# A change to a kernel

A Trainium2 kernel in raw Bass. Each change is traced through the code before it is run; then its result is given, and at the end why.

## The inputs

From the reference program:

~~~python
kernel_name = 'mk_seq_postln_d1_jaxref_r8_73ab13'
~~~

The reference program's inputs, by name, type and shape:

~~~text
L0_attn_x: float32 [2, 1024, 256]
L0_attn_qkv: float32 [256, 768]
L0_attn_o_proj: float32 [256, 256]
L0_attn_gamma: float32 [256]
L0_attn_beta: float32 [256]
L0_ffn_wq: float32 [256, 2048]
L0_ffn_bq: float32 [2048]
L0_ffn_wk: float32 [256, 2048]
L0_ffn_bk: float32 [2048]
L0_ffn_wv: float32 [256, 2048]
L0_ffn_bv: float32 [2048]
L0_ffn_wo: float32 [2048, 256]
L0_ffn_bo: float32 [256]
L0_ffn_ln1_w: float32 [256]
L0_ffn_ln1_b: float32 [256]
L0_ffn_ln2_w: float32 [256]
L0_ffn_ln2_b: float32 [256]
L0_ffn_w_gate: float32 [256, 4]
L0_ffn_we1: float32 [4, 256, 256]
L0_ffn_be1: float32 [4, 256]
L0_ffn_we2: float32 [4, 256, 256]
L0_ffn_be2: float32 [4, 256]
~~~

## The kernel

This version passes the check below. Parts that the changes do not touch are left out, as marked.

~~~python
from contextlib import ExitStack
import numpy as np
import concourse.bass as bass
from concourse import mybir
F32 = mybir.dt.float32
F32R = mybir.dt.float32r
BF16 = mybir.dt.bfloat16
ALU = mybir.AluOpType
ACT = mybir.ActivationFunctionType
AX = mybir.AxisListType
P = 128
BATCH, T, D = 2, 1024, 256
NT = T // P
KD = D // P
HEADS, HD = 16, 128
PAIRS = HEADS // 2
EXPERTS, INNER = 4, 256
EPS = 1e-5
CH = 512
NC = T // CH
TC = CH // P
# ... lines 22 to 27 left out
LAST = UNITS - 1
# ... lines 29 to 39 left out
def same_rows_before(u):
    if u in (2, 4):
# ... lines 42 to 48 stand in the diff
def by_blocks(u):
    return u in TURNED
# ... lines 51 to 56 left out
TAIL = ((0, 1), (2,), (3,))
# ... lines 58 to 60 left out
    def __init__(self, sem, order, step=1):
        self.sem, self.step, self.signalled = sem, step, 0
        self.place = {key: n for n, key in enumerate(order)}
    def at(self, *key):
        return (self.place[key] + 1) * self.step
# ... lines 66 to 71 left out
        self.sem, self.n = sem, 0
# ... lines 73 to 75 left out
def build(nc, A):
    with ExitStack() as ctx:
        def sb(name, shape, dt=F32):
            return ctx.enter_context(nc.sbuf_tensor(name, shape, dt))
# ... lines 80 to 114 left out
        values = sb("values", [P, 2, NT, D])
# ... lines 116 to 122 stand in the diff
        prob_b = sb("prob_b", [P, 2, T])
# ... lines 124 to 139 left out
        wo_lo = sb("wo_lo", [P, 2, D], F32R)
# ... lines 141 to 148 stand in the diff
        recip = sb("recip", [P, NC, TC])
# ... lines 150 to 173 left out
        v_groups = [(s, g) for s in range(VALUES) for g in range(4)]
        jobs = [(job, c) for job in range(END_JOB + BATCH) for c in range(NC)][:-1]
        ln_tiles = [(job, c, k) for job in range(LN_JOBS) for c in range(NC) for k in range(KD)]
        later = [key for key in ln_tiles if key[0] >= 1]
# ... lines 178 to 184 stand in the diff
        bo_ld = sem("bo_ld")
# ... lines 186 to 211 left out
        ln_mm = event("ln_mm", ln_tiles)
# ... lines 213 to 215 left out
        hT_lo_pool = event("hT_lo_pool", later)
# ... lines 217 to 251 left out
        pT_cleared = sem("pT_cleared")
        t_copied = event("t_copied", t_groups)
        turn_done = event("turn_done", [(u, i) for u in TURNED for i in range(NT)])
        exchanged = [event(f"exchanged_{part}", [(u,) for u in TURNED], 4 * 16) for part in range(3)]
        first_mm = event("first_mm", first4)
        pv_mm = event("pv_mm", outs2)
# ... lines 258 to 303 left out
        def score_range(i):
            if i < 4:
                return slice(i * CH, i * CH + (i + 1) * P)
            width = (i + 1) * P // 2
            middle = i % 2 * 2 * CH + CH
            return slice(middle - width, middle + width)
        all_scores = ps_s[:, :, :].rearrange("p a n -> p (a n)")
        def probs(i):
            if i < 4:
# ... lines 313 to 321 stand in the diff
            out = m_bank("pv", u, c)
# ... lines 323 to 328 stand in the diff
            return slice(TC * c, TC * (c + 1))
# ... lines 330 to 363 left out
        def _(pe):
            freed = {"gate": gate_got, "sums": gate_out, "pv": o_lo, "pvs": acc_done, "wo": acc_done, "mid": gelu_done}
            last_use = [None] * 4
            recent = [0, 1]
# ... lines 368 to 416 left out
            def half_transpose(g):
                pe.wait_ge(const_done, 3)
                for k in range(KD):
# ... lines 420 to 426 left out
                    else:
                        last.then_inc(ln_mm.sem, ln_mm.up(0, 0, k))
            def ln_transpose(job, c):
                ready = rows_event(job)
                for k in range(KD):
# ... lines 432 to 438 left out
                    last.then_inc(ln_mm.sem, ln_mm.up(job, c, k))
# ... lines 440 to 444 left out
            def project_half(x, g):
                cols = slice(g * CH // 2, (g + 1) * CH // 2)
                pe.wait_ge(fold_lo[3], 1)
                for k in range(KD):
# ... lines 449 to 452 left out
                    part = slice(x * P, (x + 1) * P)
# ... lines 454 to 457 left out
            def project_q(u, x):
                j, c = QK_JC[x]
                out = take_bank("q", u, x)
                cols = slice(c * CH, (c + 1) * CH)
                if u < 2:
                    if x % 2 == 0 and u:
                        await_hT(u, c)
                    for k in range(KD):
                        if x % 2 == 0 and not u:
                            pe.wait_ge(hT_lo_dve.sem, hT_lo_dve.at(0, c, k))
                        part = slice(j * P, (j + 1) * P)
# ... lines 469 to 480 left out
            def project_v(s, g):
# ... lines 482 to 499 left out
            def scores(u, i):
# ... lines 501 to 512 left out
                for first, key, width in pieces:
                    out = all_scores[:, first:first + width]
                    keys = slice(key, key + width)
# ... lines 516 to 519 left out
                    else:
# ... lines 521 to 526 stand in the diff
                    m = t_mm.place[u, i, j]
# ... lines 528 to 531 left out
                    for k in range(size):
                        part = slice((4 * j + k) * P, (4 * j + k + 1) * P)
                        last = pe.transpose(t_bank(u, i, j)[:, k * P:(k + 1) * P], probs(i)[:, part], ident[:, :])
                    last.then_inc(t_mm.sem, t_mm.up(u, i, j))
                    last_use[2 + m % 2] = ("turn", u, i, j)
            def first_outputs(u, c, g):
                out = take_bank("pvs", u, c, g)
                pe.wait_ge(v_copied.sem, v_copied.at(u, 2 * c + g))
                for t in range(2):
                    i = 4 * c + 2 * g + t
# ... lines 542 to 549 stand in the diff
                s, h = values_of(u) % 2, half_of(u)
# ... lines 551 to 554 left out
                for j in range(tiles):
# ... lines 556 to 564 stand in the diff
                s, h, off = values_of(u) % 2, half_of(u), max(0, j - TC * c) * Q4
                out = by_quarter(m_bank("pv", u, c))[:, :, off:P]
                probs_ = moved[c].rearrange("p (g j n) -> p g j n", g=4, n=P)[:, :, j, off:P]
                return pe.matmul(out, values[:, s, j, h * HD:(h + 1) * HD], probs_, start=j == 0, stop=last)
            def early_outputs(u):
                take_bank("pv", u, 0)
                pe.wait_ge(v_copied.sem, v_copied.at(values_of(u), 1))
                pe.wait_ge(exchanged[0].sem, exchanged[0].at(u))
                for j in range(TC):
                    last = block_product(u, 0, j, j == TC - 1)
                last.then_inc(pv_mm.sem, pv_mm.up(u, 0))
            def far_outputs(u, k):
                if k == 0:
                    take_bank("pv", u, 1)
                    pe.wait_ge(exchanged[1].sem, exchanged[1].at(u))
                for j in (2 * k, 2 * k + 1):
                    block_product(u, 1, j, False)
            def near_outputs(u):
                pe.wait_ge(v_copied.sem, v_copied.at(values_of(u), 3))
                pe.wait_ge(exchanged[2].sem, exchanged[2].at(u))
                for j in range(TC, NT):
                    last = block_product(u, 1, j, j == NT - 1)
                last.then_inc(pv_mm.sem, pv_mm.up(u, 1))
            def out_project(u, c, g):
# ... lines 589 to 604 left out
            def gate_products(b, c):
# ... lines 606 to 614 left out
            def gate_logits(b, c):
                out = take_bank("gate", b, c)
                pe.wait_ge(gate_out.sem, gate_out.at(b, c))
                for t in range(TC):
                    last = pe.transpose(out[:, 2 * t * EXPERTS:2 * (t + 1) * EXPERTS], gate_st[:, t * P:(t + 1) * P],
                                        ident[0:2 * EXPERTS, 0:2 * EXPERTS])
                last.then_inc(gate_mm.sem, gate_mm.up(b, c))
            def expert_in(b, u):
# ... lines 623 to 627 left out
                for i in range(2):
                    out = take_bank("mid", b, 2 * u + i)
                    part = slice(i * P, (i + 1) * P)
# ... lines 631 to 783 left out
            def head(u):
# ... lines 785 to 803 left out
                out_project(u - 1, 1, 1)
                project_q(n, 3)
                early_outputs(u)
                project_v(v_next, 2 * half_of(u) + 1)
                scores(n, 2)
                scores(n, 3)
# ... lines 810 to 896 stand in the diff
                expert_out(0, 0, 0)
                expert_out(0, 0, 1)
                out_project(LAST, 1, 0)
                out_project(LAST, 1, 1)
                expert_out(0, 1, 0)
                ln_transpose(5, 0)
# ... lines 903 to 950 left out
                end_tile(2, 3)
# ... lines 952 to 960 stand in the diff
            def load_weights():
# ... lines 962 to 966 left out
            def high_bias_row():
                act.wait_ge(bv_added.sem, bv_added.at(PAIRS - 1, 1))
# ... lines 969 to 972 left out
            def gate_rows(b, c):
                act.wait_ge(gate_sums.sem, gate_sums.at(b, c))
                if b or c:
                    act.wait_ge(gate_mm.sem, gate_mm.at(b, 0) if c else gate_mm.at(b - 1, 1))
                else:
                    act.wait_ge(rope_done.sem, rope_done.at(LAST, 3))
                act.activation(gate_st[:, :], m_bank("sums", b, c)[0:2 * EXPERTS, :],
                               ACT.Copy).then_inc(gate_out.sem, gate_out.up(b, c))
# ... lines 981 to 984 left out
            def half_affine(g):
                if g == 0:
                    act.wait_ge(vec_ld, 16)
                cols = slice(g * CH // 2, (g + 1) * CH // 2)
                for k in range(KD):
                    if g == 0:
                        act.wait_ge(half_mm, k + 1)
                    else:
                        act.wait_ge(ln_mm.sem, ln_mm.at(0, 0, k))
# ... lines 994 to 1002 left out
            def ln_affine(job, c):
                m, b = LN_VECTORS[job], job % 2
                for k in range(KD):
                    act.wait_ge(ln_mm.sem, ln_mm.at(job, c, k))
# ... lines 1007 to 1020 left out
            def ln_rows(job, c):
                b = job % 2
                before = (job, 0) if c else (job - 1, 1)
                act.wait_ge(ln_mm.sem, ln_mm.at(*before, KD - 1))
# ... lines 1025 to 1066 left out
            def add_bias(u, x):
# ... lines 1068 to 1079 left out
            def high_qk(u, x):
                j, c = QK_JC[x]
                act.wait_ge(rope_done.sem, rope_done.at(u, x))
                act.activation(qk_hi[:, u % 2, j, c * CH:(c + 1) * CH], qc[:, ring3(u, x), :],
                               ACT.Copy).then_inc(qk_hi_done.sem, qk_hi_done.up(u, x))
            def copy_values(s, g):
                act.wait_ge(v_mm.sem, v_mm.at(s, g))
                act.activation(flat(values[:, s % 2, 2 * g:2 * g + 2, :]), m_bank("v", s, g),
                               ACT.Copy).then_inc(v_copied.sem, v_copied.up(s, g))
# ... lines 1089 to 1106 left out
            def exponent(u, i):
# ... lines 1108 to 1114 left out
                elif before[0] >= 0:
                    act.wait_ge(t_mm.sem, t_mm.at(*before, len(TG[before[1]]) - 1))
                to, scores_ = probs(i), all_scores[:, score_range(i)]
                if by_blocks(u):
                    to = to.rearrange("p (j g k) -> p j k g", g=4, k=Q4)
                    scores_ = scores_.rearrange("p (j k g) -> p j k g", g=4, k=Q4)
                act.activation(to, scores_, ACT.Exp, bias=nmax[:, u % 2, i:i + 1], scale=-1.0,
                               accum_out=rsum[:, u % 2, i:i + 1]).then_inc(exp_done.sem, exp_done.up(u, i))
# ... lines 1123 to 1130 stand in the diff
                act.wait_ge(pv_mm.sem, pv_mm.at(u, c))
                if u > 2 or c:
                    before = (u, 0) if c else (u - 1, 1)
                    act.wait_ge(wo_mm.sem, wo_mm.at(*before, 1))
                act.activation(o_cols(oT_hi, u), o_bank(u, c), ACT.Copy).then_inc(o_hi.sem, o_hi.up(u, c))
            def high_expert(m, e):
# ... lines 1137 to 1143 stand in the diff
            def gelu_mid(b, n):
# ... lines 1145 to 1151 left out
            def high_mid(b, n):
                u = n // 2
                act.wait_ge(gelu_done.sem, gelu_done.at(b, n))
                if (b, u) == LAST_EXPERT:
                    act.wait_ge(pv_mm.sem, pv_mm.at(LAST, 1))
# ... lines 1157 to 1164 left out
            def gate_exps(b, n):
                act.wait_ge(gate_in.sem, gate_in.at(b, n))
                if n == 0:
                    act.activation(prob4[:, :, :], logit[:, :, :], ACT.Exp).then_inc(gate_exp.sem, gate_exp.up(b, 0))
                else:
                    act.activation(e21[:, :, :], g1[:, :, :], ACT.Exp).then_inc(gate_exp.sem, gate_exp.up(b, 1))
# ... lines 1171 to 1288 left out
            def head(u):
# ... lines 1290 to 1315 left out
                high_o(u, 0)
                exponent(n, 1)
                high_qk(n, 2)
                copy_values(v_next, 2 * half_of(u) + 1)
                exponent(n, 2)
# ... lines 1321 to 1419 stand in the diff
                high_mid(0, 4)
# ... lines 1421 to 1483 left out
                high_mid(1, 15)
# ... lines 1485 to 1491 stand in the diff
        def _(dve):
            for j in range(1, TC):
                ins = dve.memset(pT[:, TC + j, 0:j * P], 0.0)
            ins.then_inc(pT_cleared, 1)
# ... lines 1496 to 1498 left out
            def low_fold(m):
                dve.wait_ge(fold_hi[m], 1)
                hi, lo = (wo_hi, wo_lo) if m == 3 else (wv_hi, wv_lo)
                dve.scalar_tensor_tensor(flat(lo[:, :, :]), m_bank("fold", m), S1_SCALE if m == 3 else 1.0,
                                         flat(hi[:, :, :]).bitcast(F32), ALU.mult, ALU.subtract).then_inc(fold_lo[m], 1)
            def half_stats(g):
                dve.wait_ge(x_ld[0, 0, g], 16)
                tiles = (2 * g, 2 * g + 1)
                for t in tiles:
# ... lines 1508 to 1513 left out
                part = slice(2 * g, 2 * g + 2)
# ... lines 1515 to 1527 left out
            def half_split(g):
                cols = slice(g * CH // 2, (g + 1) * CH // 2)
                for k in range(KD):
                    if g == 0:
                        dve.wait_ge(half_f, k + 1)
                        dve.tensor_copy(hT_hi[:, 0, k, cols], hf[:, k, cols]).then_inc(half_hi, 1)
# ... lines 1534 to 1546 left out
            def ln_stats(job, c):
# ... lines 1548 to 1571 left out
            def tail_stats(g):
# ... lines 1573 to 1585 left out
                dve.tensor_scalar(var[:, 1, 0, part], mv[:, 1, part, 1], EPS, None, ALU.add).then_inc(tail_var[g], 1)
# ... lines 1587 to 1597 left out
            def ln_apply(job, c):
# ... lines 1599 to 1608 left out
                else:
                    if job or c:
                        before = (job, 0) if c else (job - 1, 1)
                        dve.wait_ge(ln_mm.sem, ln_mm.at(*before, KD - 1))
# ... lines 1613 to 1615 left out
            def split_first(c):
                cols = slice(c * CH, (c + 1) * CH)
# ... lines 1618 to 1621 left out
            def low_first(u, x):
                j, c = QK_JC[x]
                cols = slice(c * CH, (c + 1) * CH)
# ... lines 1625 to 1627 left out
            def rotate(u, x):
# ... lines 1629 to 1656 left out
            def add_bias_row():
                dve.wait_ge(bob_mm, 1)
                dve.wait_ge(bo_ld, 16)
                dve.tensor_tensor(bob[:, 0, :], m_bank("bob")[:, 0:D], bo[:, :], ALU.add).then_inc(bob_done, 1)
            def row_max(u, i):
                dve.wait_ge(s_mm.sem, s_mm.at(u, i))
                s = all_scores[:, score_range(i)]
                dve.tensor_tensor_reduce(s, s, causal[:, T - (i + 1) * P:T], -1.0, ABOVE_ALL, ALU.add, ALU.min,
                                         accum_out=nmax[:, u % 2, i:i + 1]).then_inc(max_done.sem, max_done.up(u, i))
# ... lines 1666 to 1677 stand in the diff
                blocks = probs(i).rearrange("p (j g k) -> p j g k", g=4, k=Q4)
                dve.transpose(out=to, in_=blocks).then_inc(turn_done.sem, turn_done.up(u, i))
            def low_o(u, c):
                dve.wait_ge(o_hi.sem, o_hi.at(u, c))
                dve.tensor_tensor(o_cols(oT_lo, u), o_bank(u, c), o_cols(oT_hi, u).bitcast(F32),
                                  ALU.subtract).then_inc(o_lo.sem, o_lo.up(u, c))
            def invert(u, c):
                dve.wait_ge(exp_done.sem, exp_done.at(u, TC * c + TC - 1))
                dve.reciprocal(rinv[:, u % 2, tiles_of(c)], rsum[:, u % 2, tiles_of(c)]).then_inc(
                    rinv_done.sem, rinv_done.up(u, c))
            def accumulate(u, c, g):
# ... lines 1689 to 1709 left out
            def gate_copy(b, c):
                dve.wait_ge(gate_mm.sem, gate_mm.at(b, c))
                both = m_bank("gate", b, c)[:, 0:2 * TC * EXPERTS]
                dve.tensor_reduce(logit[:, tiles_of(c), :], both.rearrange("p (t h e) -> p t e h", h=2, e=EXPERTS), AX.X,
                                  ALU.add).then_inc(gate_got.sem, gate_got.up(b, c))
# ... lines 1715 to 1782 left out
            def start():
# ... lines 1784 to 1806 left out
                ln_apply(1, 0)
                invert(0, 0)
                accumulate(0, 0, 0)
                row_max(0, 5)
                accumulate(0, 0, 1)
                ln_apply(1, 1)
                ln_stats(2, 0)
                row_max(0, 6)
                scale_vectors()
                row_max(0, 7)
                low_first(1, 0)
                low_first(1, 1)
                low_qk_weights(0, 0)
                invert(0, 1)
                accumulate(0, 1, 0)
                ln_apply(2, 0)
# ... lines 1823 to 1873 left out
            def head(u):
# ... lines 1875 to 1916 left out
                accumulate(u, 0, 0)
                if by_blocks(n):
                    turn_probs(n, 2)
                accumulate(u, 0, 1)
                if by_blocks(n):
                    turn_probs(n, 3)
# ... lines 1923 to 1986 stand in the diff
                ln_stats(5, 0)
                ln_apply(5, 0)
                low_o(LAST, 1)
                accumulate(LAST, 1, 0)
                accumulate(LAST, 1, 1)
                ln_stats(5, 1)
# ... lines 1993 to 2042 left out
                tail_stats(2)
# ... lines 2044 to 2050 stand in the diff
        def _(pool):
# ... lines 2052 to 2066 left out
            def ln_power(job, c):
# ... lines 2068 to 2076 left out
            def half_power(g):
                part = slice(2 * g, 2 * g + 2)
# ... lines 2079 to 2087 left out
            def tail_power(g):
                pool.wait_ge(tail_var[g], 1)
                pool.wait_ge(rows_end.sem, rows_end.at(END_JOB, 1, TC - 1))
                part = slice(TAIL[g][0], TAIL[g][-1] + 1)
                pool.tensor_tensor(rstd[:, 1, 0, part], var[:, 1, 0, part], minus_half[:, 0:len(TAIL[g])],
                                   ALU.pow).then_inc(tail_rstd[g], 1)
            def ln_low(job, c):
                b, cols = job % 2, slice(c * CH, (c + 1) * CH)
                for k in range(KD):
                    pool.wait_ge(hT_hi_act.sem, hT_hi_act.at(job, c, k))
                    pool.tensor_tensor(hT_lo[:, b, k, cols], hf[:, k, :], hT_hi[:, b, k, cols].bitcast(F32),
                                       ALU.subtract).then_inc(hT_lo_pool.sem, hT_lo_pool.up(job, c, k))
# ... lines 2100 to 2107 left out
            def turn(u, x):
# ... lines 2109 to 2118 left out
            def low_qk(u, x):
                j, c = QK_JC[x]
                cols = slice(c * CH, (c + 1) * CH)
                pool.wait_ge(qk_hi_done.sem, qk_hi_done.at(u, x))
                pool.tensor_tensor(qk_lo[:, u % 2, j, cols], qc[:, ring3(u, x), :], qk_hi[:, u % 2, j, cols].bitcast(F32),
                                   ALU.subtract).then_inc(qk_lo_done.sem, qk_lo_done.up(u, x))
            def low_expert(m, e):
                pool.wait_ge(we_hi.sem, we_hi.at(m, e))
                pool.tensor_tensor(we_dst(m, e, 1), wst[:, e % 2, :], we_dst(m, e, 0).bitcast(F32),
                                   ALU.subtract).then_inc(we_lo.sem, we_lo.up(m, e))
            def add_row(b, c):
                if b == 0 and c == 0:
                    pool.wait_ge(bob_done, 1)
                pool.wait_ge(acc_done.sem, acc_done.at(unit_of(PAIRS - 1, b, 1), c, 1))
                x = acc[:, b, tiles_of(c), :]
                pool.tensor_tensor(x, x, bob[:, :, :].to_broadcast([P, TC, D]),
                                   ALU.add).then_inc(bob_added.sem, bob_added.up(b, c))
# ... lines 2136 to 2153 left out
            def low_mid(b, n):
                pool.wait_ge(mid_hi_done.sem, mid_hi_done.at(b, n))
                u = n // 2
                pool.tensor_tensor(mid_part(1, u, n % 2), gelu[:, n % 2, :], mid_part(0, u, n % 2).bitcast(F32),
                                   ALU.subtract).then_inc(mid_lo_done.sem, mid_lo_done.up(b, n))
            def low_last(g):
                b, u = LAST_EXPERT
                cols = slice(g * CH // 2, (g + 1) * CH // 2)
# ... lines 2162 to 2208 left out
            def head(u):
# ... lines 2210 to 2214 left out
                low_qk(n, 1)
                turn(n, 2)
                turn(n, 3)
                low_qk(n, 2)
                low_qk(n, 3)
                if r == 0:
# ... lines 2221 to 2267 stand in the diff
                low_mid(0, 4)
                low_mid(0, 5)
                low_mid(0, 6)
                ln_low(5, 0)
                low_mid(0, 7)
                low_mid(0, 8)
# ... lines 2274 to 2300 left out
                low_mid(1, 12)
                low_mid(1, 13)
                ln_power(7, 0)
                low_last(0)
                low_last(1)
                tail_power(0)
# ... lines 2307 to 2313 stand in the diff
        def _(sp):
            def load_x(b, c):
                for g in range(2):
                    part = slice(TC * c + 2 * g, TC * c + 2 * g + 2)
                    sp.dma_start(acc[:, b, part, :], A["x_tiles"][b, c, :, 2 * g:2 * g + 2, :]).then_inc(x_ld[b, c, g], 16)
            def load_half(g):
                part = slice(2 * g, 2 * g + 2)
                sp.dma_start(acc[:, 0, part, :], A["x_tiles"][0, 0, :, part, :]).then_inc(x_ld[0, 0, g], 16)
# ... lines 2322 to 2342 left out
            def exchange(u, part):
                c = 0 if part == 0 else 1
                if part < 2:
                    sp.wait_ge(turn_done.sem, turn_done.at(u, TC * c + TC - 1))
                    sp.wait_ge(pv_mm.sem, pv_mm.at(u - 1, c))
                source, to = (x.rearrange("p (g j n) -> p g j n", g=4, n=P) for x in (turned[c], moved[c]))
                tiles = tiles_of(1) if part == 2 else tiles_of(0)
                for g in range(4):
                    sp.dma_start(to[:, g, tiles, :], source[g * Q4:(g + 1) * Q4, :, tiles, :]).then_inc(
                        exchanged[part].sem, 16)
# ... lines 2353 to 2358 left out
            def load_x1(b, c):
                sp.wait_ge(spilled[b, c], 16)
                if b == 0:
                    sp.wait_ge(rope_done.sem, rope_done.at(LAST, 3))
                else:
                    sp.wait_ge(x1_added.sem, x1_added.at(0, c))
                sp.dma_start(flat(x1_back[:, tiles_of(c), :]), spill[b, c]).then_inc(x1_ld[b, c], 16)
            def load_expert(m, e):
                n = we_hi.place[m, e]
                if n >= 2:
                    sp.wait_ge(we_lo.sem, n - 1)
                else:
                    sp.wait_ge(wqk_lo_done.sem, wqk_lo_done.at(PAIRS - 1, 1))
                    sp.wait_ge(wv_lo_done.sem, wv_lo_done.at(PAIRS - 1))
                sp.dma_start(wst[:, e % 2, :], A["expert_1" if m == 1 else "expert_2"][e]).then_inc(
                    we_ld[e % 2].sem, we_ld[e % 2].up(m, e))
            def load_be2():
                sp.wait_ge(qk_lo_done.sem, qk_lo_done.at(LAST, 3))
                sp.dma_start(flat(be2), A["L0_ffn_be2"].rearrange("e n -> (e n)").partition_broadcast(P)).then_inc(be2_ld, 16)
# ... lines 2378 to 2383 left out
            def store_tail(g):
                b, c = LAST_EXPERT[0], NC - 1
                first, end = TAIL[g][0], TAIL[g][-1] + 1
                sp.wait_ge(tail_rows_done[g], 1)
                sp.dma_start(dram_rows(A["out"], b, c)[:, first:end, :],
                             out_st[:, TC * c + first:TC * c + end, :]).then_inc(tail_stored, 16)
# ... lines 2390 to 2418 left out
            def head(u):
# ... lines 2420 to 2430 left out
                exchange(u, 1)
                exchange(u, 2)
# ... lines 2433 to 2449 stand in the diff
                store(0, 1)
                store(1, 0)
                store_tail(0)
                store_tail(1)
# ... lines 2454 to 2460 stand in the diff
_COLUMNS = ["L0_attn_gamma", "L0_ffn_ln1_w", "L0_ffn_ln2_w", "L0_attn_beta", "L0_ffn_ln1_b", "L0_ffn_ln2_b",
# ... lines 2462 to 2498 left out
~~~

## The check

Each version is built for the chip and then run in the instruction-level simulator with its race detector on. The run must end, and the outputs must be finite and agree with the reference within bounds. A version can fail by a data race, a semaphore race, a deadlock, NaN or inf, wrong values, a read of memory that it has not written, or a refusal by the build. The simulator fills memory that was never written with NaN and refuses most reads of bytes that still belong to an earlier tile. The race detector takes semaphore waits and drains, with what follows from them, as order. Queue order serves between TensorE's matmuls and transposes, except in the row-tile case below; on another engine it does not order a compute instruction's write after an earlier compute instruction's read, whatever the distance. It also counts as data races, when nothing orders them, two engines on one PSUM bank and 32-partition quadrant, reads included; two matmuls from different row tiles of one tiling mode into one bank and quadrant; and two Pool instructions in which different Q7 cores both read or both write the same 16 partitions, the cores being counted from each operand's start partition. A wait on an engine's compute instruction covers its earlier compute instructions. Most reads of SBUF or PSUM bytes last written under another tensor's name are refused, padding included.

## Change 1, to the kernel above

~~~diff
--- before.py
+++ after.py
@@ -42,7 +42,7 @@
         return None
     return u - 1 if u % 2 else u - 3
 VALUES = values_of(LAST) + 1
-TURNED = range(3, LAST - 2)
+TURNED = range(3, LAST)
 Q4 = 32
 QK_JC = ((0, 0), (1, 0), (0, 1), (1, 1))
 TG = [[i + 1] if i < 4 else [4, i - 3] for i in range(NT)]
@@ -116,7 +116,8 @@
         pT = sb("pT", [P, NT, CH])
         we2 = sb("we2", [P, 2, EXPERTS * CH], F32R)
         mids_ = sb("mids", [P, 2, 2, CH], F32R)
-        early_pT = sb("early_pT", [P, TC, CH])
+        early_pT = mids_[:, :, :, :].rearrange("p a b n -> p (a b) n").bitcast(F32)
+        turn0 = sb("turn0", [P, TC * CH])
         oT_hi = sb("oT_hi", [P, CH], F32R)
         oT_lo = sb("oT_lo", [P, CH], F32R)
         prob_s = sb("prob_s", [P, 10 * P])
@@ -141,8 +142,8 @@
         shared_ln = sb("shared_ln", [P, TC * CH])
         rows = shared_ln[:, 0:TC * D].rearrange("p (t d) -> p t d", d=D)
         hf = shared_ln[:, TC * D:TC * CH].rearrange("p (k n) -> p k n", n=CH)
-        turned = (shared_ln[:, :], pT[:, :, :].rearrange("p j n -> p (j n)"))
-        moved = tuple(x.rearrange("p j n -> p (j n)") for x in (early_pT[:, :, :], we2[:, :, :].bitcast(F32)))
+        turned = (turn0[:, :], pT[:, :, :].rearrange("p j n -> p (j n)"))
+        moved = tuple(x.rearrange("p j n -> p (j n)") for x in (early_pT, we2[:, :, :].bitcast(F32)))
         stats = sb("stats", [P, NC, TC, 6])
         mv = sb("mv", [P, NC, TC, 2])
         var = sb("var", [P, NC, 2, TC])
@@ -178,7 +179,7 @@
         pair_halves = [(p, h) for p in range(PAIRS) for h in range(2)]
         chunks = [(b, c) for b in range(BATCH) for c in range(NC)]
         mids = [(b, n) for b in range(BATCH) for n in range(16)]
-        we_pieces = [(m, e) for m in (2, 1) for e in range(EXPERTS)]
+        we_pieces = [(m, e) for m in (1, 2) for e in range(EXPERTS)]
         const_done = sem("const_done")
         nothing_done = sem("nothing_done")
         x_ld = {(b, c, g): sem(f"x_ld_{b}{c}{g}") for b, c in chunks for g in range(2)}
@@ -313,9 +314,6 @@
                 first = (0, 1, 3, 6)[i] * P
                 return prob_s[:, first:first + (i + 1) * P]
             return prob_b[:, i % 2, 0:(i + 1) * P]
-        def transposed(i, j):
-            first = 4 * j + (4 if i < 4 else 0)
-            return slice(first, first + TG[i][j]), slice(i % 4 * P, (i % 4 + 1) * P)
         def by_quarter(x):
             return x.rearrange("p (g q) -> p g q", g=4)
         def o_bank(u, c):
@@ -323,6 +321,8 @@
             return out.rearrange("p (g i q) -> p i g q", g=4, i=TC) if by_blocks(u) else out
         def o_cols(x, u):
             return x[:, :].rearrange("p (i g q) -> p i g q", g=4, i=TC) if by_blocks(u) else x[:, :]
+        def pT_of(u, c):
+            return turn0[:, :].rearrange("p (j n) -> p j n", n=CH) if (u, c) == (LAST, 0) else pT[:, TC * (1 - c):, :]
         def t_bank(u, i, j):
             return ps_t[:, t_mm.place[u, i, j] % 2, :]
         def tiles_of(c):
@@ -521,6 +521,8 @@
                         last = product(out, (qk_hi[:, s, 0, tile], qk_lo[:, s, 0, tile]),
                                        (qk_hi[:, s, 1, keys], qk_lo[:, s, 1, keys]), True, True)
                 last.then_inc(s_mm.sem, s_mm.up(u, i))
+            def two_banks():
+                recent[:] = [n for n in recent if n < 2]
             def transposes(u, i):
                 pe.wait_ge(exp_done.sem, exp_done.at(u, i))
                 for j, size in enumerate(TG[i]):
@@ -542,8 +544,7 @@
                     pe.wait_ge(t_copied.sem, t_copied.at(u, i, len(TG[i]) - 1))
                     cols = slice(i % 4 * P, (i % 4 + 1) * P)
                     for j in range(i + 1):
-                        slot = j + (4 if c == 0 else 0)
-                        last = pe.matmul(out[:, t * D:(t + 1) * D], pT[:, slot, cols], values[:, u, j, :], start=j == 0,
+                        last = pe.matmul(out[:, t * D:(t + 1) * D], pT_of(u, c)[:, j, cols], values[:, u, j, :], start=j == 0,
                                          stop=j == i)
                 last.then_inc(first_mm.sem, first_mm.up(u, c, g))
             def outputs(u, c):
@@ -556,9 +557,8 @@
                     if c == 1 and j == TC:
                         pe.wait_ge(t_copied.sem, t_copied.at(u, 7, 1))
                     off = max(0, j - TC * c) * P
-                    slot = j + (4 if c == 0 else 0)
                     vals = slice(h * HD, (h + 1) * HD)
-                    last = pe.matmul(out[:, off:CH], values[:, s, j, vals], pT[:, slot, off:CH], start=j == 0,
+                    last = pe.matmul(out[:, off:CH], values[:, s, j, vals], pT_of(u, c)[:, j, off:CH], start=j == 0,
                                      stop=j == tiles - 1)
                 last.then_inc(pv_mm.sem, pv_mm.up(u, c))
             def block_product(u, c, j, last):
@@ -810,87 +810,54 @@
                 out_project(u, 0, 0)
                 out_project(u, 0, 1)
             def ends():
-                far_outputs(TURNED[-1], 0)
-                far_outputs(TURNED[-1], 1)
-                near_outputs(TURNED[-1])
-                scores(LAST - 2, 4)
-                transposes(LAST - 2, 0)
-                transposes(LAST - 2, 1)
-                project_q(LAST - 1, 0)
-                project_q(LAST - 1, 1)
-                scores(LAST - 2, 5)
-                transposes(LAST - 2, 2)
-                out_project(LAST - 3, 1, 0)
-                transposes(LAST - 2, 3)
-                scores(LAST - 2, 6)
-                out_project(LAST - 3, 1, 1)
-                project_q(LAST - 1, 2)
-                outputs(LAST - 2, 0)
-                transposes(LAST - 2, 4)
-                project_q(LAST - 1, 3)
-                scores(LAST - 2, 7)
-                transposes(LAST - 2, 5)
-                out_project(LAST - 2, 0, 0)
-                project_v(VALUES - 1, 2)
-                transposes(LAST - 2, 6)
-                scores(LAST - 1, 0)
+                project_q(LAST, 0)
+                project_q(LAST, 1)
+                scores(LAST - 1, 4)
+                far_outputs(LAST - 2, 0)
+                scores(LAST - 1, 5)
+                far_outputs(LAST - 2, 1)
                 bias_row()
-                scores(LAST - 1, 1)
-                out_project(LAST - 2, 0, 1)
-                scores(LAST - 1, 2)
-                transposes(LAST - 2, 7)
-                project_v(VALUES - 1, 3)
-                outputs(LAST - 2, 1)
-                transposes(LAST - 1, 0)
-                project_q(LAST, 0)
-                scores(LAST - 1, 3)
-                transposes(LAST - 1, 1)
-                scores(LAST - 1, 4)
+                scores(LAST - 1, 6)
+                near_outputs(LAST - 2)
+                scores(LAST - 1, 7)
                 out_project(LAST - 2, 1, 0)
-                project_q(LAST, 1)
-                transposes(LAST - 1, 2)
+                scores(LAST, 0)
+                project_q(LAST, 2)
+                scores(LAST, 1)
                 out_project(LAST - 2, 1, 1)
-                scores(LAST - 1, 5)
-                transposes(LAST - 1, 3)
-                scores(LAST - 1, 6)
-                project_q(LAST, 2)
-                outputs(LAST - 1, 0)
-                transposes(LAST - 1, 4)
-                scores(LAST - 1, 7)
-                transposes(LAST - 1, 5)
                 project_q(LAST, 3)
-                transposes(LAST - 1, 6)
-                scores(LAST, 0)
-                ln_transpose(4, 0)
-                scores(LAST, 1)
-                transposes(LAST - 1, 7)
+                early_outputs(LAST - 1)
+                scores(LAST, 2)
+                scores(LAST, 3)
                 out_project(LAST - 1, 0, 0)
-                scores(LAST, 2)
                 out_project(LAST - 1, 0, 1)
-                ln_transpose(4, 1)
-                scores(LAST, 3)
-                outputs(LAST - 1, 1)
+                two_banks()
                 transposes(LAST, 0)
                 transposes(LAST, 1)
                 scores(LAST, 4)
+                transposes(LAST, 2)
+                far_outputs(LAST - 1, 0)
+                scores(LAST, 5)
+                far_outputs(LAST - 1, 1)
+                transposes(LAST, 3)
+                near_outputs(LAST - 1)
+                scores(LAST, 6)
+                transposes(LAST, 4)
+                out_project(LAST - 1, 1, 0)
+                out_project(LAST - 1, 1, 1)
+                ln_transpose(4, 0)
+                scores(LAST, 7)
+                outputs(LAST, 0)
+                ln_transpose(4, 1)
                 gate_products(0, 0)
-                transposes(LAST, 2)
-                out_project(LAST - 1, 1, 0)
-                scores(LAST, 5)
-                transposes(LAST, 3)
                 gate_logits(0, 0)
-                scores(LAST, 6)
-                out_project(LAST - 1, 1, 1)
-                outputs(LAST, 0)
-                transposes(LAST, 4)
-                gate_products(0, 1)
-                scores(LAST, 7)
                 transposes(LAST, 5)
-                gate_logits(0, 1)
                 out_project(LAST, 0, 0)
                 out_project(LAST, 0, 1)
+                gate_products(0, 1)
                 transposes(LAST, 6)
                 expert_in(0, 0)
+                gate_logits(0, 1)
                 transposes(LAST, 7)
                 expert_in(0, 1)
                 outputs(LAST, 1)
@@ -952,9 +919,8 @@
                 end_tile(3, 3)
             start()
             recent[:0] = [2, 3]
-            for u in TURNED:
+            for u in TURNED[:-1]:
                 head(u)
-            recent[:] = [n for n in recent if n < 2]
             ends()
         @block.scalar
         def _(act):
@@ -1123,8 +1089,11 @@
             def copy_p(u, i):
                 for j, size in enumerate(TG[i]):
                     act.wait_ge(t_mm.sem, t_mm.at(u, i, j))
-                    slots, cols = transposed(i, j)
-                    act.activation(pT[:, slots, cols],
+                    to, cols = pT_of(u, i // TC)[:, TC * j:TC * j + size, :], slice(i % TC * P, (i % TC + 1) * P)
+                    if (u, j) == (LAST, 0) and i % TC == 0:
+                        for part in ((0,), (1, 2))[i // TC]:
+                            act.wait_ge(exchanged[part].sem, exchanged[part].at(u - 1))
+                    act.activation(to[:, :, cols],
                                    t_bank(u, i, j)[:, 0:size * P].rearrange("p (j q) -> p j q", q=P),
                                    ACT.Copy).then_inc(t_copied.sem, t_copied.up(u, i, j))
             def high_o(u, c):
@@ -1137,7 +1106,7 @@
                 act.wait_ge(we_ld[e % 2].sem, we_ld[e % 2].at(m, e))
                 if e == 0:
                     if m == 2:
-                        act.wait_ge(pv_mm.sem, pv_mm.at(LAST - 2, 1))
+                        act.wait_ge(pv_mm.sem, pv_mm.at(LAST - 1, 1))
                     else:
                         act.wait_ge(s_mm.sem, s_mm.at(LAST - 1, NT - 1))
                 act.activation(we_dst(m, e, 0), wst[:, e % 2, :], ACT.Copy).then_inc(we_hi.sem, we_hi.up(m, e))
@@ -1321,99 +1290,63 @@
                 high_qk(n, 3)
                 exponent(n, 3)
             def ends():
-                high_o(TURNED[-1], 1)
-                copy_p(LAST - 2, 0)
-                copy_p(LAST - 2, 1)
-                exponent(LAST - 2, 4)
-                add_bias(LAST - 1, 0)
-                add_bias(LAST - 1, 1)
-                copy_p(LAST - 2, 2)
                 high_gates()
-                exponent(LAST - 2, 5)
-                copy_p(LAST - 2, 3)
                 high_bias_row()
-                add_bias(LAST - 1, 2)
-                high_qk(LAST - 1, 0)
-                high_o(LAST - 2, 0)
-                high_qk(LAST - 1, 1)
-                copy_p(LAST - 2, 4)
-                add_bias(LAST - 1, 3)
-                exponent(LAST - 2, 6)
-                copy_p(LAST - 2, 5)
-                exponent(LAST - 2, 7)
-                copy_values(VALUES - 1, 2)
-                copy_p(LAST - 2, 6)
-                exponent(LAST - 1, 0)
-                copy_p(LAST - 2, 7)
-                high_qk(LAST - 1, 2)
-                copy_values(VALUES - 1, 3)
-                high_qk(LAST - 1, 3)
-                exponent(LAST - 1, 1)
-                copy_p(LAST - 1, 0)
+                add_bias(LAST, 0)
+                add_bias(LAST, 1)
+                exponent(LAST - 1, 4)
+                high_qk(LAST, 0)
+                exponent(LAST - 1, 5)
+                high_qk(LAST, 1)
                 high_o(LAST - 2, 1)
-                exponent(LAST - 1, 2)
-                add_bias(LAST, 0)
-                high_expert(2, 0)
-                copy_p(LAST - 1, 1)
-                exponent(LAST - 1, 3)
-                add_bias(LAST, 1)
-                copy_p(LAST - 1, 2)
-                exponent(LAST - 1, 4)
-                high_expert(2, 1)
-                copy_p(LAST - 1, 3)
-                exponent(LAST - 1, 5)
-                high_qk(LAST, 0)
+                exponent(LAST - 1, 6)
+                exponent(LAST - 1, 7)
                 add_bias(LAST, 2)
+                exponent(LAST, 0)
+                add_bias(LAST, 3)
                 high_o(LAST - 1, 0)
-                copy_p(LAST - 1, 4)
-                high_qk(LAST, 1)
-                exponent(LAST - 1, 6)
-                copy_p(LAST - 1, 5)
-                exponent(LAST - 1, 7)
-                add_bias(LAST, 3)
-                copy_p(LAST - 1, 6)
+                exponent(LAST, 1)
                 high_qk(LAST, 2)
-                ln_affine(4, 0)
-                copy_p(LAST - 1, 7)
-                ln_affine(4, 1)
-                exponent(LAST, 0)
-                exponent(LAST, 1)
                 exponent(LAST, 2)
                 high_qk(LAST, 3)
                 exponent(LAST, 3)
                 copy_p(LAST, 0)
-                high_o(LAST - 1, 1)
-                high_expert(2, 2)
                 copy_p(LAST, 1)
                 exponent(LAST, 4)
-                high_expert(2, 3)
-                gate_rows(0, 0)
+                high_expert(1, 0)
                 copy_p(LAST, 2)
                 copy_p(LAST, 3)
                 exponent(LAST, 5)
-                high_expert(1, 0)
+                high_o(LAST - 1, 1)
+                high_expert(1, 1)
+                exponent(LAST, 6)
+                copy_p(LAST, 4)
+                ln_affine(4, 0)
                 high_o(LAST, 0)
-                copy_p(LAST, 4)
-                gate_rows(0, 1)
-                exponent(LAST, 6)
+                ln_affine(4, 1)
+                gate_rows(0, 0)
+                high_expert(1, 2)
                 copy_p(LAST, 5)
                 exponent(LAST, 7)
-                high_expert(1, 1)
+                high_expert(1, 3)
+                gate_rows(0, 1)
+                gate_exps(0, 0)
                 copy_p(LAST, 6)
-                gate_exps(0, 0)
+                high_expert(2, 0)
                 gelu_mid(0, 0)
                 high_mid(0, 0)
                 gelu_mid(0, 1)
                 copy_p(LAST, 7)
                 gelu_mid(0, 2)
-                high_expert(1, 2)
+                high_expert(2, 1)
                 high_mid(0, 1)
                 gate_exps(0, 1)
                 gelu_mid(0, 3)
                 high_mid(0, 2)
-                high_expert(1, 3)
+                high_expert(2, 2)
                 high_o(LAST, 1)
                 high_mid(0, 3)
+                high_expert(2, 3)
                 ln_rows(5, 0)
                 ln_affine(5, 0)
                 gelu_mid(0, 4)
@@ -1485,7 +1418,7 @@
                 end_rows(1, 0)
                 tail_rows()
             start()
-            for u in TURNED:
+            for u in TURNED[:-1]:
                 head(u)
             ends()
         @block.vector
@@ -1666,12 +1599,9 @@
             def turn_probs(u, i):
                 c = i // TC
                 dve.wait_ge(exp_done.sem, exp_done.at(u, i))
-                if (u, i) == (TURNED[0], 0):
-                    dve.wait_ge(ln_mm.sem, ln_mm.at(3, 1, KD - 1))
-                    dve.wait_ge(hT_lo_pool.sem, hT_lo_pool.at(3, 1, KD - 1))
-                elif (u, i) == (TURNED[0], TC):
+                if (u, i) == (TURNED[0], TC):
                     dve.wait_ge(pv_mm.sem, pv_mm.at(u - 1, 1))
-                elif i % TC == 0:
+                elif u > TURNED[0] and i % TC == 0:
                     for part in ((0,), (1, 2))[c]:
                         dve.wait_ge(exchanged[part].sem, exchanged[part].at(u - 1))
                 to = turned[c].rearrange("p (g j i q) -> p j i g q", g=4, i=TC, q=Q4)[:, 0:i + 1, i % TC, :, :]
@@ -1923,64 +1853,48 @@
                 invert(u, 1)
             dve.wait_ge(const_done, 1)
             def ends():
-                low_o(TURNED[-1], 1)
-                invert(LAST - 2, 0)
-                row_max(LAST - 2, 4)
-                rotate(LAST - 1, 0)
-                row_max(LAST - 2, 5)
-                rotate(LAST - 1, 1)
-                accumulate(LAST - 3, 1, 0)
-                accumulate(LAST - 3, 1, 1)
-                row_max(LAST - 2, 6)
-                rotate(LAST - 1, 2)
-                low_o(LAST - 2, 0)
-                rotate(LAST - 1, 3)
-                row_max(LAST - 2, 7)
-                accumulate(LAST - 2, 0, 0)
-                row_max(LAST - 1, 0)
-                add_bias_row()
-                accumulate(LAST - 2, 0, 1)
-                ln_stats(4, 0)
-                row_max(LAST - 1, 1)
-                row_max(LAST - 1, 2)
-                ln_apply(4, 0)
-                low_o(LAST - 2, 1)
-                row_max(LAST - 1, 3)
                 rotate(LAST, 0)
-                invert(LAST - 2, 1)
-                accumulate(LAST - 2, 1, 0)
                 row_max(LAST - 1, 4)
                 rotate(LAST, 1)
+                invert(LAST - 1, 0)
+                row_max(LAST - 1, 5)
+                turn_probs(LAST - 1, 4)
+                row_max(LAST - 1, 6)
+                turn_probs(LAST - 1, 5)
+                low_o(LAST - 2, 1)
+                row_max(LAST - 1, 7)
+                turn_probs(LAST - 1, 6)
+                add_bias_row()
+                row_max(LAST, 0)
+                accumulate(LAST - 2, 1, 0)
+                turn_probs(LAST - 1, 7)
+                rotate(LAST, 2)
                 accumulate(LAST - 2, 1, 1)
-                row_max(LAST - 1, 5)
-                row_max(LAST - 1, 6)
-                ln_stats(4, 1)
-                rotate(LAST, 2)
-                row_max(LAST - 1, 7)
+                row_max(LAST, 1)
+                rotate(LAST, 3)
                 low_o(LAST - 1, 0)
-                rotate(LAST, 3)
-                ln_apply(4, 1)
-                invert(LAST - 1, 0)
-                row_max(LAST, 0)
-                row_max(LAST, 1)
-                accumulate(LAST - 1, 0, 0)
-                invert(LAST - 1, 1)
-                accumulate(LAST - 1, 0, 1)
                 row_max(LAST, 2)
                 row_max(LAST, 3)
+                accumulate(LAST - 1, 0, 0)
+                accumulate(LAST - 1, 0, 1)
+                invert(LAST - 1, 1)
+                invert(LAST, 0)
+                ln_stats(4, 0)
+                row_max(LAST, 4)
+                ln_apply(4, 0)
+                ln_stats(4, 1)
+                row_max(LAST, 5)
                 low_o(LAST - 1, 1)
-                row_max(LAST, 4)
+                row_max(LAST, 6)
                 accumulate(LAST - 1, 1, 0)
-                row_max(LAST, 5)
+                accumulate(LAST - 1, 1, 1)
+                row_max(LAST, 7)
+                low_o(LAST, 0)
+                ln_apply(4, 1)
                 gate_copy(0, 0)
-                row_max(LAST, 6)
-                invert(LAST, 0)
-                accumulate(LAST - 1, 1, 1)
-                low_o(LAST, 0)
-                row_max(LAST, 7)
-                gate_copy(0, 1)
                 accumulate(LAST, 0, 0)
                 accumulate(LAST, 0, 1)
+                gate_copy(0, 1)
                 gating_1(0)
                 gating_2(0)
                 invert(LAST, 1)
@@ -2044,7 +1958,7 @@
                 tail_rows(1)
                 tail_rows(2)
             start()
-            for u in TURNED:
+            for u in TURNED[:-1]:
                 head(u)
             ends()
         @block.gpsimd
@@ -2221,47 +2135,39 @@
                     low_o_weights(p, 1)
                 if r == 3:
                     low_o_weights(p + 1, 0)
-                if r == 1:
+                if r == 1 and p + 1 < PAIRS:
                     low_v_weights(p + 1)
             def ends():
-                turn(LAST - 1, 0)
-                turn(LAST - 1, 1)
-                low_qk(LAST - 1, 0)
                 low_gates()
                 low_bias_row()
-                low_qk(LAST - 1, 1)
-                turn(LAST - 1, 2)
-                turn(LAST - 1, 3)
-                add_row(0, 0)
-                low_qk(LAST - 1, 2)
-                low_qk(LAST - 1, 3)
-                ln_power(4, 0)
-                low_expert(2, 0)
                 turn(LAST, 0)
-                add_row(0, 1)
                 turn(LAST, 1)
                 low_qk(LAST, 0)
                 low_qk(LAST, 1)
                 turn(LAST, 2)
+                turn(LAST, 3)
+                low_qk(LAST, 2)
+                low_qk(LAST, 3)
+                add_row(0, 0)
+                add_row(0, 1)
+                ln_power(4, 0)
                 ln_power(4, 1)
                 ln_low(4, 0)
-                low_qk(LAST, 2)
-                turn(LAST, 3)
-                low_expert(2, 1)
-                low_qk(LAST, 3)
-                low_expert(2, 2)
-                ln_low(4, 1)
-                low_expert(2, 3)
                 low_expert(1, 0)
                 low_expert(1, 1)
+                ln_low(4, 1)
+                low_expert(1, 2)
+                low_expert(1, 3)
+                low_expert(2, 0)
                 low_mid(0, 0)
+                low_mid(0, 1)
+                low_expert(2, 1)
                 add_row(1, 0)
-                low_mid(0, 1)
-                ln_power(5, 0)
-                low_expert(1, 2)
+                low_expert(2, 2)
                 low_mid(0, 2)
                 low_mid(0, 3)
-                low_expert(1, 3)
+                low_expert(2, 3)
+                ln_power(5, 0)
                 add_row(1, 1)
                 add_x1(0, 0)
                 ln_power(5, 1)
@@ -2307,7 +2213,7 @@
                 tail_power(1)
                 tail_power(2)
             start()
-            for u in TURNED:
+            for u in TURNED[:-1]:
                 head(u)
             ends()
         @block.sync
@@ -2433,17 +2339,19 @@
                 if by_blocks(n):
                     exchange(n, 0)
             def ends():
+                load_expert(1, 0)
+                load_expert(1, 1)
+                exchange(LAST - 1, 1)
+                exchange(LAST - 1, 2)
+                load_expert(1, 2)
+                load_be2()
+                load_x1(0, 0)
+                load_expert(1, 3)
                 load_expert(2, 0)
+                load_x1(0, 1)
                 load_expert(2, 1)
                 load_expert(2, 2)
                 load_expert(2, 3)
-                load_expert(1, 0)
-                load_be2()
-                load_x1(0, 0)
-                load_expert(1, 2)
-                load_x1(0, 1)
-                load_expert(1, 1)
-                load_expert(1, 3)
                 load_x1(1, 1)
                 load_x1(1, 0)
                 store(0, 0)
@@ -2454,7 +2362,7 @@
                 store_tail(2)
                 finish()
             start()
-            for u in TURNED:
+            for u in TURNED[:-1]:
                 head(u)
             ends()
 _INS = ["L0_ffn_wo", "L0_ffn_bo", "L0_ffn_w_gate", "L0_ffn_be2"]
~~~

### Trace

**Step 1. Hunks in order.**
- `TURNED = range(3, LAST)`: with 16 heads and 2 batches, LAST is 33, so TURNED goes from 3..30 to 3..32.
- `early_pT` becomes an F32 view of `mids_`. A new `turn0` has TC*CH fp32.
- `turned[0]` moves from `shared_ln` to `turn0`. `moved[0]` is now `mids_`.
- `we_pieces` is reordered: expert_1 first.
- `transposed` goes and `pT_of` comes: unit (33, 0) uses `turn0`, the rest use `pT`.
- `two_banks()` trims `recent` inside PE `ends()`.
- `first_outputs`, `outputs` and `copy_p` use `pT_of`; `copy_p` gains waits on `exchanged`.
- `high_expert(2, 0)` waits on `pv_mm.at(LAST - 1, 1)`.
- `turn_probs` drops its `ln_mm` and `hT_lo_pool` waits for unit 3.
- `ends()` is rewritten on all five queues, the heads run over `TURNED[:-1]`, and Pool guards `low_v_weights`.

**Step 2. Space and views.** `early_pT` was 4*512*4 = 8192 bytes per partition and `turn0` is 2048*4 = 8192, so the total does not grow. `mids_` [P,2,2,512] regroups to [P,4,512], the shape of the old `early_pT`; it keeps one tensor name and 4-byte elements.

**Step 3. Does `pT_of` keep the slots?** For i < 4 the old slots were 4..4+i+1; `pT[:, TC * (1 - c):, :]` with c=0 starts at 4, and j=0 takes size i+1. For i=6, j=1 the old slots were 4..6; c=1 starts at 0 and TC*j=4, size 3. They agree.

**Step 4. Can `copy_p(33, ...)` overwrite bytes an exchange still reads?** `turn0` is read by `exchange(32, 0)` and `pT` by `exchange(32, 1)` and `exchange(32, 2)`. `for part in ((0,), (1, 2))[i // TC]` waits on part 0 at i=0 and on parts 1 and 2 at i=4, j=0, with the full 64 for each unit. The later copies follow on the same queue, behind those waits.

**Step 5. Is `mids_` free when the experts write it?** The reader is `early_outputs(32)`, which raises `pv_mm(32, 0)`. `high_o(LAST - 1, 0)` waits for that on ScalarE ahead of `high_mid(1, 14)` and `high_mid(1, 15)`, and `low_last` follows `mid_hi_done`. Any early use of `mids_` lies in lines left out.

**Step 6. `we2` and expert_1.** `moved[1]` is `we2`, last read by `near_outputs(32)`; `pv_mm.at(LAST - 1, 1)` covers that. Expert_1 still waits on `s_mm.at(LAST - 1, NT - 1)`. In `load_expert`, piece n waits for `we_lo` >= n-1. Parity e % 2 equals n % 2, so each staging slot is released by its own predecessor.

**Step 7. Removed waits for unit 3.** They guarded `shared_ln` against `turned[0]`. `turn0` has no earlier writer, and `u > TURNED[0]` keeps the waits of later units.

**Step 8. The extra heads.** Head 30's successor 31 now runs as a head and does `project_v` groups 2 and 3, which `ends()` drops. For u=31, r=1, p=7, the guard stops `low_v_weights(8)`. Other heads' conditions are left out.

**Step 9. PE against the other queues, first part.** `scores(33, 0)` follows `scores(32, 7)`, and ScalarE runs `exponent(32, 6)` and `exponent(32, 7)` without needing unit 33's scores. `early_outputs(32)` needs `exchange(32, 0)`, issued in head 31. `low_o(32, 0)` comes after `rotate(LAST, 3)`, which needs `project_q(LAST, 3)`, earlier on PE. No cycle up to `two_banks()`.

**Step 10. Banks after `two_banks()`.** `recent[:] = [n for n in recent if n < 2]` leaves banks 0 and 1; banks 2 and 3 belong to the transposes, as `last_use[2 + m % 2]` shows, until `transposes(LAST, 7)`. Takes from there: pv(32,1); wo(32,1,0); wo(32,1,1); two for `ln_transpose(4, 0)`; pv(33,0); two for `ln_transpose(4, 1)`; sums(0,0); gate(0,0); wo(33,0,0); wo(33,0,1); sums(0,1); mid(0,0); mid(0,1); gate(0,1). Up to wo(33,0,1) each release is reachable: for example ln(4,1) needs `low_o(33, 0)`, which sits after `row_max(LAST, 7)` on VectorE, and `scores(LAST, 7)` is earlier on PE.

**Step 11. Does gate(0,1) find a bank?** The PE order is `gate_products(0, 1)`, `transposes(LAST, 6)`, `expert_in(0, 0)`, `gate_logits(0, 1)`. `expert_in(0, 0)` runs `take_bank("mid", b, 2 * u + i)` for i = 0 and 1. The first takes the bank of wo(33,0,1), released by `accumulate(LAST, 0, 1)`; the second takes that of sums(0,1), released by `gate_rows(0, 1)`. Both come. Now both banks hold mids. `gate_logits(0, 1)` takes a third, so by the table `"mid": gelu_done` it must wait for a gelu of (0,0) or (0,1). With two banks this holds for any choice of bank, although the body of `take_bank` is left out.

**Step 12. When does ScalarE run that gelu?** Its order is `gate_rows(0, 1)`, `gate_exps(0, 0)`, `copy_p(LAST, 6)`, `high_expert(2, 0)`, `gelu_mid(0, 0)`. `gate_exps(0, 0)` stops at `act.wait_ge(gate_in.sem, gate_in.at(b, n))` and then reads all of `logit[:, :, :]`, both chunks.

**Step 13. Who raises `gate_in(0, 0)`?** The body of `gating_1` is left out, but the logits of chunk 1 come only from `gate_copy(0, 1)`, which does `dve.wait_ge(gate_mm.sem, gate_mm.at(b, c))`. VectorE has `gate_copy(0, 1)` directly before `gating_1(0)`. `gate_mm(0, 1)` is raised only by the last transpose of `gate_logits(0, 1)`.

**Step 14. The cycle.** `gate_logits(0, 1)` waits for `gelu_mid(0, 0)`. That stands behind `gate_exps(0, 0)` on ScalarE, a strict FIFO by the Trainium skill's PSUM page. `gate_exps` waits for `gating_1(0)`, behind `gate_copy(0, 1)`, which waits for `gate_logits(0, 1)`. Could the old order have had this? There `gate_logits(0, 1)` came before `out_project(LAST, 0, 0)` and before `expert_in(0, 0)`, so the gate bank was taken before any mid. The move past `expert_in(0, 0)` creates the cycle.

**Step 15. Remaining places.** `load_expert(1, 3)` sits behind `load_x1(0, 0)`, as expert_1 loads did before; its `rope_done` wait is met early. `low_expert(2, 0)` precedes `low_mid(0, 0)` on Pool and follows `high_expert(2, 0)`, which itself is behind the stuck `gate_exps`.

**Step 16. Weighing.** The buffer moves close on visible waits. The cycle of step 14 does not depend on timing; only the unseen body of `take_bank` or a hidden return of banks 2 and 3 could undo it. The forecast is that PE, ScalarE and VectorE stop around `gate_logits(0, 1)`.

Verdict before the run: it deadlocks (chance of passing: 6 in 100).

### Result

The version read memory that it had not written, or went out of bounds.

~~~text
RuntimeError: Attempt to read data for sbuf tensor turn0 (id: 31) accessed memory that's partially uninitialized
~~~

## Trying a fix

The message names `turn0`, tensor id 31, as partly unwritten. `turn_probs` writes `[:, 0:i + 1, i % TC, :, :]`, so for tiles 0 to 3 it fills 10 of 16 (j, i) blocks and leaves 6 * 128 = 768 of 2048 columns. `exchange(3, 0)` reads all four j whole. The change of `turned` from `shared_ln`, likely filled by earlier LN work, to the new `turn0` exposed this. `block_product` never uses those blocks, so any finite fill serves; clearing beside `pT`, behind `pT_cleared`, keeps the four DMAs. The cycle of step 14 is still ahead, so `gate_logits(0, 1)` must precede `expert_in(0, 0)`. `pT` has its memset already.

~~~diff
--- before.py
+++ after.py
@@ -857,6 +857,6 @@
                 gate_products(0, 1)
                 transposes(LAST, 6)
+                gate_logits(0, 1)
                 expert_in(0, 0)
-                gate_logits(0, 1)
                 transposes(LAST, 7)
                 expert_in(0, 1)
@@ -1424,4 +1424,5 @@
         @block.vector
         def _(dve):
+            dve.memset(turn0[:, :], 0.0)
             for j in range(1, TC):
                 ins = dve.memset(pT[:, TC + j, 0:j * P], 0.0)
@@ -1600,5 +1601,7 @@
                 c = i // TC
                 dve.wait_ge(exp_done.sem, exp_done.at(u, i))
-                if (u, i) == (TURNED[0], TC):
+                if (u, i) == (TURNED[0], 0):
+                    dve.wait_ge(pT_cleared, 1)
+                elif (u, i) == (TURNED[0], TC):
                     dve.wait_ge(pv_mm.sem, pv_mm.at(u - 1, 1))
                 elif u > TURNED[0] and i % TC == 0:
~~~

The memset fills all 2048 columns before any turn, the wait on `pT_cleared` orders the turns after it, and `turn_done` carries that to the exchange. In the tail, gate(0,1) now takes the bank of wo(33,0,1), and the second mid waits for `gate_copy(0, 1)`, which is reachable. No space or count is added. The risk is a fault in left-out lines: an early use of `mids_`, or a bank or event order in the rewritten tail. Chance of passing: 66 in 100.

The patched version passed the check.

The pass confirms that written bytes cure the refused read; the patched version was not run on a chip. The message names no reader, and the call of `exchange(3, 0)` lies in left-out lines, so naming it was a guess. "must precede" is too strong: as far as the printed lines show, ScalarE could instead run `gelu_mid(0, 0)` before `gate_exps(0, 0)`; the body of `gelu_mid` is left out, and this order was not run. The three hunks ran only together, so neither the wait on `pT_cleared` nor the move is proven alone. Nothing of the change's buffers is given up.

## Why change 1 failed

The rule that decides comes from the stated check: most reads of never-written memory are refused, whether or not a product later uses the bytes.

Before the change `turned[0]` was `shared_ln[:, :]`. Its views `rows` and `hf` tile it completely, and the earlier layer norms had likely filled it, so stale but written values were moved.

On a chip the stale bytes would be moved and never multiplied, so the memset changes no result.

The trace in hindsight. Step 7 stopped short: "`turn0` has no earlier writer" was used to excuse the dropped waits, and the other consequence was not asked: who fills the bytes that `turn_probs` skips. Step 4 named `exchange(32, 0)` as a reader of `turn0` but compared only order, not extent. Step 2 settled size and shape alone. Step 16's "The buffer moves close on visible waits" left this open, since no wait supplies bytes that were never written.

No run reached the cycle of steps 11 to 14 with the order that makes it: the failing run stopped at a read likely made in unit 3, long before `ends()`, and the patched version has `gate_logits(0, 1)` before `expert_in(0, 0)`. The printed queue orders support the cycle, with `take_bank` and `gating_1` left out. Even so it comes later, so step 16 ranked the wrong fault first.

To carry over. When a buffer that is written in part and read whole moves from a reused tensor to a new one, compare the written extent with the read extent, since the old tensor's earlier contents may have been what made the read legal.
